# Tail of the last batch: the final normalised tile is finished and stored in two column halves, and the Pool engine's shift adds for the last batch are reordered

A Trainium2 kernel in raw Bass, reviewed for correctness before it was run.

## The reference

~~~python
import numpy as np
import jax
import jax.numpy as jnp
def _softmax(x, axis=-1):
    return jax.nn.softmax(x, axis=axis)
def _gelu(x):
    return jax.nn.gelu(x, approximate=True)
def _silu(x):
    return jax.nn.silu(x)
def _sigmoid(x):
    return jax.nn.sigmoid(x)
def _layernorm(x, axis=-1, eps=1e-05):
    m = jnp.mean(x, axis=axis, keepdims=True)
    v = jnp.var(x, axis=axis, keepdims=True)
    return (x - m) / jnp.sqrt(v + eps)
def _scatter_add(tgt, idx, src, axis=0):
    return tgt.at[idx].add(src)
def _segment_sum(src, seg, n):
    return jax.ops.segment_sum(src, seg, n)
kernel_name = 'mk_cond_seq_d1_seqx_r4_b5667f'
def setup_inputs(seed: int=0):
    np.random.seed(seed)
    _w = jnp.asarray
    def _rec_inputs():
        import jax
        import jax.numpy as jnp
        _rk = jax.random.key(seed)
        x = -1.528e-05 + 0.9999 * jax.random.normal(jax.random.fold_in(_rk, 1), (4, 512, 512), jnp.float32)
        _lenS = 512 - jax.random.randint(jax.random.fold_in(_rk, 7), (4,), 0, max(1, 512 // 4) + 1, jnp.int32)
        _lenS2 = 512 - jax.random.randint(jax.random.fold_in(_rk, 8), (4,), 0, max(1, 512 // 4) + 1, jnp.int32)
        itok_B_1_2 = jax.random.randint(jax.random.fold_in(_rk, 11), (4,), 1, 3, jnp.int32)
        return (x, itok_B_1_2)
    x, itok_B_1_2 = _rec_inputs()
    def _L0_cond_setup():
        import jax, jax.numpy as jnp
        import numpy as np
        B, S, H = (8, 512, 512)
        BN = 256
        E = 3
        LN_EPS = 1e-05
        key = jax.random.key(seed)
        ks = jax.random.split(key, 8)
        stream = jax.random.randint(ks[0], (B,), 0, E, dtype=jnp.int32)
        hidden_states = jax.random.normal(ks[1], (B, S, H), dtype=jnp.float32)
        W_down = jax.random.normal(ks[2], (E, H, BN), dtype=jnp.float32) * 0.02
        b_down = jnp.zeros((E, BN), dtype=jnp.float32)
        W_up = jax.random.normal(ks[3], (E, BN, H), dtype=jnp.float32) * 0.02
        b_up = jnp.zeros((E, H), dtype=jnp.float32)
        ln_w = jnp.ones((E, H), dtype=jnp.float32)
        ln_b = jnp.zeros((E, H), dtype=jnp.float32)
        return {'stream': stream, 'hidden_states': hidden_states, 'W_down': W_down, 'b_down': b_down, 'W_up': W_up, 'b_up': b_up, 'ln_w': ln_w, 'ln_b': ln_b}
    _L0_cond_all = _L0_cond_setup()
    _L0_cond_in = {k: v for k, v in _L0_cond_all.items() if k in ('W_down', 'b_down', 'W_up', 'b_up', 'ln_w', 'ln_b')}
    del _L0_cond_all
    return {'x': x, 'itok_B_1_2': itok_B_1_2, 'L0_cond_W_down': _L0_cond_in['W_down'], 'L0_cond_b_down': _L0_cond_in['b_down'], 'L0_cond_W_up': _L0_cond_in['W_up'], 'L0_cond_b_up': _L0_cond_in['b_up'], 'L0_cond_ln_w': _L0_cond_in['ln_w'], 'L0_cond_ln_b': _L0_cond_in['ln_b']}
def reference(x, itok_B_1_2, L0_cond_W_down, L0_cond_b_down, L0_cond_W_up, L0_cond_b_up, L0_cond_ln_w, L0_cond_ln_b):
    import jax
    import jax.numpy as jnp
    def _L0_cond_ref(stream, hidden_states, W_down, b_down, W_up, b_up, ln_w, ln_b):
        import jax, jax.numpy as jnp
        import numpy as np
        B, S, H = (8, 512, 512)
        BN = 256
        E = 3
        LN_EPS = 1e-05
        Wd = W_down[stream]
        bd = b_down[stream]
        Wu = W_up[stream]
        bu = b_up[stream]
        g = ln_w[stream]
        b = ln_b[stream]
        residual = hidden_states
        h = jnp.einsum('bsh,bhk->bsk', hidden_states, Wd) + bd[:, None, :]
        h = jax.nn.gelu(h, approximate=False)
        h = jnp.einsum('bsk,bkh->bsh', h, Wu) + bu[:, None, :]
        h = residual + h
        mean = jnp.mean(h, axis=-1, keepdims=True)
        var = jnp.mean(jnp.square(h - mean), axis=-1, keepdims=True)
        h = (h - mean) * jax.lax.rsqrt(var + LN_EPS)
        return h * g[:, None, :] + b[:, None, :]
    x = _L0_cond_ref(itok_B_1_2, x, L0_cond_W_down, L0_cond_b_down, L0_cond_W_up, L0_cond_b_up, L0_cond_ln_w, L0_cond_ln_b)
    return x
_drawn_inputs = setup_inputs
def setup_inputs(seed=0):
    import zlib
    import numpy as np
    out = dict(_drawn_inputs(seed))
    spreads = {'L0_cond_b_down': (0.0, 0.416),
     'L0_cond_b_up': (0.0, 0.1),
     'L0_cond_ln_w': (1.0, 0.2),
     'L0_cond_ln_b': (0.0, 0.1)}
    factors = {}
    for name, (base, spread) in spreads.items():
        noise = np.random.default_rng([zlib.crc32(name.encode()), seed]).standard_normal(out[name].shape)
        drawn = base * np.exp(spread * noise) if base else spread * noise
        out[name] = jnp.asarray(drawn.astype(out[name].dtype))
    for name, factor in factors.items():
        out[name] = (out[name] * factor).astype(out[name].dtype)
    return out
~~~

## The kernel before

This version passed the check below.

~~~python
from contextlib import ExitStack
import concourse.bass as bass
from concourse import mybir
F32 = mybir.dt.float32
F32R = mybir.dt.float32r
ACT = mybir.ActivationFunctionType
ALU = mybir.AluOpType
P = 128
WARM_UP_PRODUCTS = 8
EPS = 1e-5
def conditional_adapter_kernel(
    nc: bass.Bass,
    x_cols: bass.AP,
    expert_of_batch: bass.AP,
    weights: bass.AP,
    ln_rows: bass.AP,
    out: bass.AP,
):
    B, _, KT, S = x_cols.shape
    H = KT * P
    BN = (weights.shape[2] - KT) // (2 * KT * P + 1) * P
    JT = BN // P
    TT = S // P
    WD0 = JT + KT
    WU0 = WD0 + KT * BN
    WROW = WU0 + JT * H
    HALF = KT // 2
    assert WROW == weights.shape[2]
    out_rows = out.rearrange("b (p t) h -> b p t h", t=TT)
    with ExitStack() as ctx:
        def sb(name, shape, dt=F32):
            return ctx.enter_context(nc.sbuf_tensor(name, shape, dt))
        def sem(name):
            return ctx.enter_context(nc.semaphore(name))
        def pair(name):
            return [sem(f"{name}{p}") for p in range(2)]
        x_raw = sb("x_raw", [P, 2, KT, S])
        x_res = sb("x_res", [P, 2, KT, S])
        x_hi = sb("x_hi", [P, 2, KT, S], F32R)
        x_lo = sb("x_lo", [P, 2, KT, S], F32R)
        w_raw = sb("w_raw", [P, 2, WROW])
        wd_hi = sb("wd_hi", [P, 2, KT, BN], F32R)
        wd_lo = sb("wd_lo", [P, 2, KT, BN], F32R)
        wu_hi = sb("wu_hi", [P, 2, JT, H], F32R)
        wu_lo = sb("wu_lo", [P, 2, JT, H], F32R)
        hid_hi = sb("hid_hi", [P, 2, JT, S], F32R)
        hid_lo = sb("hid_lo", [P, 2, JT, S], F32R)
        ln_gb = sb("ln_gb", [P, 2, 2, H])
        result = sb("result", [P, 2, TT, H])
        stats = sb("stats", [P, 2, TT, 6])
        mean_var = sb("mean_var", [P, 2, TT, 2])
        var_eps = sb("var_eps", [P, 2, TT])
        rstd = sb("rstd", [P, 2, TT])
        minus_half = sb("minus_half", [P, TT])
        ident = sb("ident", [P, P])
        hid_ps = ctx.enter_context(nc.psum_tensor("hid_ps", [P, 2, JT, S], F32))
        y_ps = ctx.enter_context(nc.psum_tensor("y_ps", [P, TT, H], F32))
        def raw_wd(p, k0, k1):
            return w_raw[:, p, WD0 + k0 * BN:WD0 + k1 * BN].rearrange("q (k n) -> q k n", n=BN)
        def raw_wu(p, j0, j1):
            return w_raw[:, p, WU0 + j0 * H:WU0 + j1 * H].rearrange("q (j n) -> q j n", n=H)
        first_x_in = [sem(f"first_x_in{k}") for k in range(KT)]
        x_in = [[sem(f"x_in{p}{c}") for c in range(2)] for p in range(2)]
        first_wd_in = [sem(f"first_wd_in{c}") for c in range(2)]
        wd_in = pair("wd_in")
        wu_in = pair("wu_in")
        ln_in = pair("ln_in")
        stored = [[sem(f"stored{p}{c}") for c in range(2)] for p in range(2)]
        stored_last = [sem(f"stored_last{t}") for t in range(TT)]
        ident_zero = sem("ident_zero")
        ident_done = sem("ident_done")
        half_done = sem("half_done")
        x_hi_done = sem("x_hi_done")
        x_lo_done = sem("x_lo_done")
        x_res_done = sem("x_res_done")
        wd_hi_done = sem("wd_hi_done")
        wd_lo_done = sem("wd_lo_done")
        wu_hi_done = sem("wu_hi_done")
        wu_lo_done = [sem(f"wu_lo_done{j}") for j in range(JT)]
        first_x_hi_done = sem("first_x_hi_done")
        first_x_lo_done = sem("first_x_lo_done")
        first_wd_hi_done = sem("first_wd_hi_done")
        first_wd_lo_done = sem("first_wd_lo_done")
        hid_ps_done = sem("hid_ps_done")
        hid_hi_done = sem("hid_hi_done")
        hid_done = sem("hid_done")
        hid_lo_done = sem("hid_lo_done")
        res_placed = sem("res_placed")
        y_done = sem("y_done")
        stats_done = sem("stats_done")
        mean_done = sem("mean_done")
        var_done = sem("var_done")
        rstd_done = sem("rstd_done")
        centred = sem("centred")
        scaled = sem("scaled")
        norm_done = sem("norm_done")
        last_norm_done = sem("last_norm_done")
        def loaded(eng, semaphore, b):
            eng.wait_ge(semaphore, 16 * (b // 2 + 1))
        def x_loaded(eng, b, k):
            if b == 0:
                eng.wait_ge(first_x_in[k], 16)
            else:
                eng.wait_ge(x_in[b % 2][k // HALF], 16 * ((b + 1) // 2))
        block = ctx.enter_context(nc.Block())
        @block.sync
        def _(sp):
            def load_x(b, c):
                p = b % 2
                ks = slice(HALF * c, HALF * (c + 1))
                if b >= 2:
                    sp.wait_ge(x_res_done, KT * (b - 2) + HALF * (c + 1))
                    if b == 2:
                        sp.wait_ge(hid_ps_done, JT)
                    else:
                        sp.wait_ge(x_lo_done, KT * (b - 3) + HALF * (c + 1))
                sp.dma_start(x_raw[:, p, ks, :], x_cols[b, :, ks, :]).then_inc(x_in[p][c], 16)
            def row_of(e):
                return weights[bass.ds(e, 1), :, :].rearrange("e q n -> (e q) n")
            def load_wd(b, e):
                p = b % 2
                if b == 0:
                    mid = WD0 + BN
                    sp.dma_start(w_raw[:, 0, 0:mid], row_of(e)[:, 0:mid]).then_inc(first_wd_in[0], 16)
                    sp.dma_start(w_raw[:, 0, mid:WU0], row_of(e)[:, mid:WU0]).then_inc(first_wd_in[1], 16)
                    return
                if b >= 2:
                    sp.wait_ge(hid_done, JT * (b - 1))
                    if b > 2:
                        sp.wait_ge(wd_lo_done, 2 * (b - 2))
                sp.dma_start(w_raw[:, p, 0:WU0], row_of(e)[:, 0:WU0]).then_inc(wd_in[p], 16)
            def load_wu(b, e):
                p = b % 2
                if b >= 2:
                    for j in range(JT):
                        sp.wait_ge(wu_lo_done[j], b - 1)
                sp.dma_start(w_raw[:, p, WU0:WROW], row_of(e)[:, WU0:WROW]).then_inc(wu_in[p], 16)
            def load_ln(b, e):
                p = b % 2
                if b >= 2:
                    sp.wait_ge(norm_done, TT * (b - 1))
                sp.dma_start(ln_gb[:, p, :, :].rearrange("q a h -> q (a h)"),
                             ln_rows[bass.ds(e, 1), :].to_broadcast([P, 2 * H])).then_inc(ln_in[p], 16)
            def store(b):
                p = b % 2
                for t in range(0, TT, 2):
                    sp.wait_ge(norm_done, TT * b + t + 2)
                    sp.dma_start(out_rows[b, :, t:t + 2, :], result[:, p, t:t + 2, :]).then_inc(stored[p][t // 2], 16)
            def store_last():
                b, p = B - 1, (B - 1) % 2
                for t in range(TT):
                    if t < TT - 2:
                        sp.wait_ge(norm_done, TT * b + t + 1)
                    else:
                        sp.wait_ge(last_norm_done, t - TT + 3)
                    sp.dma_start(out_rows[b, :, t, :], result[:, p, t, :]).then_inc(stored_last[t], 16)
            def expert_of(b):
                return sp.value_load(expert_of_batch[0:1, b:b + 1], min_val=0, max_val=weights.shape[0] - 1)
            expert = [expert_of(0)]
            load_wd(0, expert[0])
            for k in range(HALF, KT):
                sp.dma_start(x_raw[:, 0, k, :], x_cols[0, :, k, :]).then_inc(first_x_in[k], 16)
            load_wu(0, expert[0])
            load_x(1, 0)
            load_x(1, 1)
            expert.append(expert_of(1))
            load_wd(1, expert[1])
            load_wu(1, expert[1])
            load_ln(0, expert[0])
            expert.append(expert_of(2))
            expert.append(expert_of(3))
            load_x(2, 0)
            load_x(2, 1)
            load_wd(2, expert[2])
            load_wu(2, expert[2])
            load_ln(1, expert[1])
            load_x(3, 0)
            load_x(3, 1)
            load_wd(3, expert[3])
            store(0)
            load_ln(2, expert[2])
            load_wu(3, expert[3])
            store(1)
            load_ln(3, expert[3])
            store(2)
            store_last()
            for c in range(2):
                sp.wait_ge(stored[0][c], 16 * (B // 2))
                sp.wait_ge(stored[1][c], 16 * (B // 2 - 1))
            for t in range(TT):
                sp.wait_ge(stored_last[t], 16)
        @block.gpsimd
        def _(pool):
            def lo_x(b, k):
                pool.wait_ge(x_hi_done, 2 * (b - 1) + k // 2 + 1)
                if b >= 2 and k == 0:
                    pool.wait_ge(hid_ps_done, JT * (b - 1))
                nc.gpsimd.tensor_tensor(x_lo[:, b % 2, k, :], x_raw[:, b % 2, k, :],
                                        x_hi[:, b % 2, k, :].bitcast(F32), ALU.subtract).then_inc(x_lo_done, 1)
            def lo_wd(b, c):
                pool.wait_ge(wd_hi_done, b)
                nc.gpsimd.tensor_tensor(wd_lo[:, b % 2, 2 * c:2 * c + 2, :], raw_wd(b % 2, 2 * c, 2 * c + 2),
                                        wd_hi[:, b % 2, 2 * c:2 * c + 2, :].bitcast(F32),
                                        ALU.subtract).then_inc(wd_lo_done, 1)
            def lo_wu(b, j):
                pool.wait_ge(wu_hi_done, b + 1)
                if b >= 2:
                    pool.wait_ge(y_done, TT * (b - 1))
                nc.gpsimd.tensor_tensor(wu_lo[:, b % 2, j, :], raw_wu(b % 2, j, j + 1)[:, 0, :],
                                        wu_hi[:, b % 2, j, :].bitcast(F32), ALU.subtract).then_inc(wu_lo_done[j], 1)
            def inverse_std(b, t0, t1):
                pool.wait_ge(var_done, TT * b + t1)
                nc.gpsimd.tensor_tensor(rstd[:, b % 2, t0:t1], var_eps[:, b % 2, t0:t1], minus_half[:, t0:t1],
                                        ALU.pow).then_inc(rstd_done, t1 - t0)
            def add_shift(b, t):
                p = b % 2
                pool.wait_ge(scaled, t + 1)
                nc.gpsimd.tensor_tensor(result[:, p, t, :], result[:, p, t, :], ln_gb[:, p, 1, :],
                                        ALU.add).then_inc(norm_done, 1)
            nc.gpsimd.memset(ident[:], 0.0).then_inc(ident_zero, 1)
            nc.gpsimd.memset(minus_half[:], -0.5).then_inc(half_done, 1)
            pool.wait_ge(ident_zero, 1)
            nc.gpsimd.affine_select(out=ident[:], in_=ident[:], compare_op=ALU.not_equal, fill=1.0, base=0,
                                    pattern=[[-1, P]], channel_multiplier=1).then_inc(ident_done, 1)
            pool.wait_ge(half_done, 1)
            pool.wait_ge(first_wd_hi_done, 1)
            nc.gpsimd.tensor_tensor(wd_lo[:, 0, :, P:BN], raw_wd(0, 0, KT)[:, :, P:BN],
                                    wd_hi[:, 0, :, P:BN].bitcast(F32), ALU.subtract).then_inc(first_wd_lo_done, 1)
            lo_wu(0, 0)
            for b in range(B):
                more = b + 1 < B
                if more:
                    lo_x(b + 1, 0)
                if b:
                    inverse_std(b - 1, 0, 2)
                if more:
                    lo_x(b + 1, 1)
                    lo_wd(b + 1, 0)
                if b:
                    inverse_std(b - 1, 2, TT)
                if more:
                    lo_wd(b + 1, 1)
                    lo_x(b + 1, 2)
                    lo_x(b + 1, 3)
                    lo_wu(b + 1, 0)
            for t in range(TT):
                inverse_std(B - 1, t, t + 1)
                if 1 <= t < TT - 1:
                    add_shift(B - 1, t - 1)
        @block.scalar
        def _(act):
            def hi_x(b, c):
                p = b % 2
                x_loaded(act, b, HALF * c)
                if b >= 2 and c == 0:
                    act.wait_ge(hid_ps_done, JT * (b - 1))
                nc.scalar.activation(x_hi[:, p, 2 * c:2 * c + 2, :], x_raw[:, p, 2 * c:2 * c + 2, :],
                                     ACT.Copy).then_inc(x_hi_done, 1)
            def wd_loaded(b):
                if b == 0:
                    act.wait_ge(first_wd_in[0], 16)
                    act.wait_ge(first_wd_in[1], 16)
                else:
                    act.wait_ge(wd_in[b % 2], 16 * ((b + 1) // 2))
            def hi_wd(b):
                p = b % 2
                wd_loaded(b)
                nc.scalar.activation(wd_hi[:, p, :, :], raw_wd(p, 0, KT), ACT.Copy).then_inc(wd_hi_done, 1)
            def first_hi_wd():
                wd_loaded(0)
                nc.scalar.activation(wd_hi[:, 0, :, P:BN], raw_wd(0, 0, KT)[:, :, P:BN],
                                     ACT.Copy).then_inc(first_wd_hi_done, 1)
            def hi_wu(b):
                p = b % 2
                loaded(act, wu_in[p], b)
                if b >= 2:
                    act.wait_ge(y_done, TT * (b - 1))
                nc.scalar.activation(wu_hi[:, p, :, :], raw_wu(p, 0, JT), ACT.Copy).then_inc(wu_hi_done, 1)
            def residual(b):
                p = b % 2
                wd_loaded(b)
                if b >= 2:
                    act.wait_ge(res_placed, TT * (b - 1))
                for k in range(KT):
                    x_loaded(act, b, k)
                    nc.scalar.activation(x_res[:, p, k, :], x_raw[:, p, k, :], ACT.Identity,
                                         bias=w_raw[:, p, JT + k:JT + k + 1]).then_inc(x_res_done, 1)
            def gelu(b, j):
                p = b % 2
                act.wait_ge(hid_ps_done, JT * b + j + 1)
                nc.scalar.activation(hid_hi[:, p, j, :], hid_ps[:, p, j, :], ACT.Gelu,
                                     bias=w_raw[:, p, j:j + 1]).then_inc(hid_hi_done, 1)
                nc.scalar.activation(hid_ps[:, p, j, :], hid_ps[:, p, j, :], ACT.Gelu,
                                     bias=w_raw[:, p, j:j + 1]).then_inc(hid_done, 1)
            def scale(b, t):
                p = b % 2
                act.wait_ge(rstd_done, TT * b + t + 1)
                act.wait_ge(centred, TT * b + t + 1)
                nc.scalar.activation(result[:, p, t, :], result[:, p, t, :], ACT.Copy,
                                     scale=rstd[:, p, t:t + 1]).then_inc(scaled, 1)
            for k in range(HALF):
                act.dma_start(x_raw[:, 0, k, :], x_cols[0, :, k, :]).then_inc(first_x_in[k], 16)
            def gelu_half(b, half, j):
                p = b % 2
                q = p if half == 0 else 1 - p
                tokens = slice(half * S // 2, (half + 1) * S // 2)
                act.wait_ge(hid_ps_done, JT * (b + half) + j + 1)
                nc.scalar.activation(hid_hi[:, p, j, tokens], hid_ps[:, q, j, 0:S // 2], ACT.Gelu,
                                     bias=w_raw[:, p, j:j + 1]).then_inc(hid_hi_done, 1)
                nc.scalar.activation(hid_ps[:, q, j, 0:S // 2], hid_ps[:, q, j, 0:S // 2], ACT.Gelu,
                                     bias=w_raw[:, p, j:j + 1]).then_inc(hid_done, 1)
            nc.scalar.preload_act_table(ACT.Gelu)
            first_hi_wd()
            residual(0)
            hi_wu(0)
            for b in range(B - 1):
                hi_x(b + 1, 0)
                if b == 0:
                    gelu(b, 0)
                    gelu(b, 1)
                    hi_wd(b + 1)
                    hi_x(b + 1, 1)
                    hi_wu(b + 1)
                else:
                    hi_wd(b + 1)
                    hi_x(b + 1, 1)
                    gelu(b, 0)
                    hi_wu(b + 1)
                    gelu(b, 1)
                residual(b + 1)
            for half in range(2):
                for j in range(JT):
                    gelu_half(B - 1, half, j)
            for t in range(TT - 2):
                scale(B - 1, t)
        @block.vector
        def _(dve):
            def first_split_x():
                for k in range(KT):
                    x_loaded(dve, 0, k)
                    nc.vector.tensor_copy(x_hi[:, 0, k, :], x_raw[:, 0, k, :]).then_inc(first_x_hi_done, 1)
                    dve.wait_ge(first_x_hi_done, k + 1)
                    nc.vector.tensor_tensor(x_lo[:, 0, k, :], x_raw[:, 0, k, :], x_hi[:, 0, k, :].bitcast(F32),
                                            ALU.subtract).then_inc(first_x_lo_done, 1)
            def lo_hidden(b, j):
                p = b % 2
                dve.wait_ge(hid_done, JT * b + j + 1)
                nc.vector.tensor_tensor(hid_lo[:, p, j, :], hid_ps[:, p, j, :], hid_hi[:, p, j, :].bitcast(F32),
                                        ALU.subtract).then_inc(hid_lo_done, 1)
            def lo_hidden_half(b, half, j):
                p = b % 2
                q = p if half == 0 else 1 - p
                tokens = slice(half * S // 2, (half + 1) * S // 2)
                dve.wait_ge(hid_done, JT * (b + half) + j + 1)
                nc.vector.tensor_tensor(hid_lo[:, p, j, tokens], hid_ps[:, q, j, 0:S // 2],
                                        hid_hi[:, p, j, tokens].bitcast(F32), ALU.subtract).then_inc(hid_lo_done, 1)
            def lo_wu(b, j):
                dve.wait_ge(wu_hi_done, b + 1)
                nc.vector.tensor_tensor(wu_lo[:, b % 2, j, :], raw_wu(b % 2, j, j + 1)[:, 0, :],
                                        wu_hi[:, b % 2, j, :].bitcast(F32), ALU.subtract).then_inc(wu_lo_done[j], 1)
            def tile_stats(b, t):
                dve.wait_ge(y_done, TT * b + t + 1)
                nc.vector.bn_stats(stats[:, b % 2, t, :], y_ps[:, t, :]).then_inc(stats_done, 1)
            def moments(b, t):
                n = TT * b + t + 1
                dve.wait_ge(stats_done, n)
                nc.vector.bn_aggr(mean_var[:, b % 2, t, :], stats[:, b % 2, t, :]).then_inc(mean_done, 1)
            def shift_var(b, t0, t1):
                dve.wait_ge(mean_done, TT * b + t1)
                nc.vector.tensor_scalar(var_eps[:, b % 2, t0:t1], mean_var[:, b % 2, t0:t1, 1], EPS, None,
                                        ALU.add).then_inc(var_done, t1 - t0)
            def centre(b, t):
                p = b % 2
                n = TT * b + t + 1
                dve.wait_ge(mean_done, n)
                if b >= 2:
                    dve.wait_ge(stored[p][t // 2], 16 * (b // 2))
                if t == 0:
                    loaded(dve, ln_in[p], b)
                nc.vector.scalar_tensor_tensor(out=result[:, p, t, :], in0=y_ps[:, t, :],
                                               scalar=mean_var[:, p, t, 0:1], in1=ln_gb[:, p, 0, :],
                                               op0=ALU.subtract, op1=ALU.mult).then_inc(centred, 1)
            def scale(b, t):
                p = b % 2
                n = TT * b + t + 1
                dve.wait_ge(rstd_done, n)
                dve.wait_ge(centred, n)
                done = last_norm_done if n > B * TT - 2 else norm_done
                nc.vector.scalar_tensor_tensor(out=result[:, p, t, :], in0=result[:, p, t, :],
                                               scalar=rstd[:, p, t:t + 1], in1=ln_gb[:, p, 1, :],
                                               op0=ALU.mult, op1=ALU.add).then_inc(done, 1)
            first_split_x()
            lo_wu(0, 1)
            for j in range(JT):
                lo_hidden(0, j)
            for b in range(B - 1):
                for t in range(0, TT, 2):
                    tile_stats(b, t)
                    tile_stats(b, t + 1)
                    moments(b, t)
                    moments(b, t + 1)
                    centre(b, t)
                    shift_var(b, t, t + 2)
                    centre(b, t + 1)
                if b + 1 < B - 1:
                    scale(b, 0)
                    lo_hidden(b + 1, 0)
                    scale(b, 1)
                    lo_wu(b + 1, 1)
                    lo_hidden(b + 1, 1)
                    scale(b, 2)
                    scale(b, 3)
                else:
                    lo_wu(b + 1, 1)
                    lo_hidden_half(b + 1, 0, 0)
                    lo_hidden_half(b + 1, 0, 1)
                    scale(b, 0)
                    lo_hidden_half(b + 1, 1, 0)
                    scale(b, 1)
                    scale(b, 2)
                    tile_stats(b + 1, 0)
                    moments(b + 1, 0)
                    shift_var(b + 1, 0, 1)
                    centre(b + 1, 0)
                    lo_hidden_half(b + 1, 1, 1)
                    scale(b, 3)
            b = B - 1
            for t in range(1, TT):
                tile_stats(b, t)
                moments(b, t)
                shift_var(b, t, t + 1)
                centre(b, t)
            scale(b, TT - 2)
            scale(b, TT - 1)
        @block.tensor
        def _(pe):
            def warm_up():
                pe.wait_ge(ident_done, 1)
                for _ in range(WARM_UP_PRODUCTS):
                    nc.tensor.matmul(y_ps[:, 0, 0:P], ident[:], ident[:], start=True, stop=True)
            def down_whole(b, j):
                for k in range(KT):
                    x_loaded(pe, b, k)
                    if k < 2:
                        pe.wait_ge(first_wd_in[k], 16)
                    last = nc.tensor.matmul(hid_ps[:, b % 2, j, :], raw_wd(b % 2, k, k + 1)[:, 0, j * P:(j + 1) * P],
                                            x_raw[:, b % 2, k, :], start=(k == 0), stop=(k == KT - 1))
                last.then_inc(hid_ps_done, 1)
            def down(b, j):
                p = b % 2
                cols = slice(j * P, (j + 1) * P)
                for k in range(KT):
                    if b == 0:
                        pe.wait_ge(first_wd_hi_done, 1)
                        pe.wait_ge(first_x_hi_done, k + 1)
                    elif j == 0:
                        pe.wait_ge(wd_hi_done, b)
                        pe.wait_ge(x_hi_done, 2 * (b - 1) + k // 2 + 1)
                    nc.tensor.matmul(hid_ps[:, p, j, :], wd_hi[:, p, k, cols], x_hi[:, p, k, :],
                                     start=(k == 0), stop=False)
                    if b == 0:
                        pe.wait_ge(first_x_lo_done, k + 1)
                    elif j == 0:
                        pe.wait_ge(x_lo_done, KT * (b - 1) + k + 1)
                    nc.tensor.matmul(hid_ps[:, p, j, :], wd_hi[:, p, k, cols], x_lo[:, p, k, :],
                                     start=False, stop=False)
                    if b == 0:
                        pe.wait_ge(first_wd_lo_done, 1)
                    elif j == 0 and k % 2 == 0:
                        pe.wait_ge(wd_lo_done, 2 * (b - 1) + k // 2 + 1)
                    last = nc.tensor.matmul(hid_ps[:, p, j, :], wd_lo[:, p, k, cols], x_hi[:, p, k, :],
                                            start=False, stop=(k == KT - 1))
                last.then_inc(hid_ps_done, 1)
            def down_half(b, half, j):
                p = b % 2
                q = p if half == 0 else 1 - p
                cols = slice(j * P, (j + 1) * P)
                tokens = slice(half * S // 2, (half + 1) * S // 2)
                for k in range(KT):
                    if (half, j) == (0, 0):
                        pe.wait_ge(wd_hi_done, b)
                        pe.wait_ge(x_hi_done, 2 * (b - 1) + k // 2 + 1)
                    nc.tensor.matmul(hid_ps[:, q, j, 0:S // 2], wd_hi[:, p, k, cols], x_hi[:, p, k, tokens],
                                     start=(k == 0), stop=False)
                    if (half, j) == (0, 0):
                        pe.wait_ge(x_lo_done, KT * (b - 1) + k + 1)
                    nc.tensor.matmul(hid_ps[:, q, j, 0:S // 2], wd_hi[:, p, k, cols], x_lo[:, p, k, tokens],
                                     start=False, stop=False)
                    if (half, j) == (0, 0) and k % 2 == 0:
                        pe.wait_ge(wd_lo_done, 2 * (b - 1) + k // 2 + 1)
                    last = nc.tensor.matmul(hid_ps[:, q, j, 0:S // 2], wd_lo[:, p, k, cols], x_hi[:, p, k, tokens],
                                            start=False, stop=(k == KT - 1))
                last.then_inc(hid_ps_done, 1)
            def place_residual(b, t):
                if b:
                    pe.wait_ge(centred, TT * (b - 1) + t + 1)
                for k in range(KT):
                    last = nc.tensor.matmul(y_ps[:, t, k * P:(k + 1) * P], x_res[:, b % 2, k, t * P:(t + 1) * P],
                                            ident[:], start=(k == 0), stop=False, is_transpose=True,
                                            skip_group_check=True)
                last.then_inc(res_placed, 1)
            def up(b, t, j):
                p = b % 2
                rows = slice(t * P, (t + 1) * P)
                n = JT * b + j + 1
                if b == B - 1 and t >= 2:
                    n += JT
                if t == 0 or (t == 2 and b == B - 1):
                    pe.wait_ge(hid_hi_done, n)
                    pe.wait_ge(wu_hi_done, b + 1)
                    pe.wait_ge(wu_lo_done[j], b + 1)
                nc.tensor.matmul(y_ps[:, t, :], hid_hi[:, p, j, rows], wu_hi[:, p, j, :],
                                 start=False, stop=False, skip_group_check=True)
                nc.tensor.matmul(y_ps[:, t, :], hid_hi[:, p, j, rows], wu_lo[:, p, j, :],
                                 start=False, stop=False, skip_group_check=True)
                if t == 0 or (t == 2 and b == B - 1):
                    pe.wait_ge(hid_lo_done, n)
                last = nc.tensor.matmul(y_ps[:, t, :], hid_lo[:, p, j, rows], wu_hi[:, p, j, :],
                                        start=False, stop=(j == JT - 1), skip_group_check=True)
                if j == JT - 1:
                    last.then_inc(y_done, 1)
            warm_up()
            for b in range(B - 1):
                if b == 0:
                    down_whole(b, 0)
                else:
                    down(b, 0)
                down(b, 1)
                pe.wait_ge(x_res_done, KT * (b + 1))
                for t in range(TT):
                    place_residual(b, t)
                for t, j in [(0, 0), (1, 0), (0, 1), (1, 1), (2, 0), (2, 1), (3, 0), (3, 1)]:
                    up(b, t, j)
            b = B - 1
            down_half(b, 0, 0)
            down_half(b, 0, 1)
            down_half(b, 1, 0)
            pe.wait_ge(x_res_done, KT * (b + 1))
            place_residual(b, 0)
            place_residual(b, 1)
            up(b, 0, 0)
            up(b, 0, 1)
            down_half(b, 1, 1)
            up(b, 1, 0)
            up(b, 1, 1)
            place_residual(b, 2)
            place_residual(b, 3)
            for t in (2, 3):
                for j in range(JT):
                    up(b, t, j)
def kernel(x, itok_B_1_2, L0_cond_W_down, L0_cond_b_down, L0_cond_W_up, L0_cond_b_up, L0_cond_ln_w, L0_cond_ln_b):
    import numpy as np
    import concourse.bacc as bacc
    from concourse.bass_utils import run_bass_kernel_spmd
    x = np.asarray(x)
    B, S, H = x.shape
    E, _, BN = L0_cond_W_down.shape
    kt, jt, tt = H // P, BN // P, S // P
    by_partition = lambda a, n: np.asarray(a).reshape(E, n, P, -1).transpose(0, 2, 1, 3).reshape(E, P, -1)
    arrays = {
        "x_cols": np.ascontiguousarray(x.reshape(B, P, tt, kt, P).transpose(0, 4, 3, 2, 1).reshape(B, P, kt, S)),
        "expert_of_batch": np.ascontiguousarray(np.asarray(itok_B_1_2).reshape(1, B)),
        "weights": np.concatenate([by_partition(L0_cond_b_down, jt), by_partition(L0_cond_b_up, kt),
                                   by_partition(L0_cond_W_down, kt), by_partition(L0_cond_W_up, jt)], axis=2),
        "ln_rows": np.concatenate([np.asarray(L0_cond_ln_w), np.asarray(L0_cond_ln_b)], axis=1),
    }
    nc = bacc.Bacc("TRN2", target_bir_lowering=False, num_devices=1)
    ins = [nc.dram_tensor(name, a.shape, mybir.dt.from_np(a.dtype), kind="ExternalInput").ap()
           for name, a in arrays.items()]
    out = nc.dram_tensor("out", (B, S, H), F32, kind="ExternalOutput").ap()
    conditional_adapter_kernel(nc, *ins, out)
    r = run_bass_kernel_spmd(nc, [arrays], core_ids=[0])
    return r.results[0]["out"]
~~~

## The change

The change shortens the end of the kernel. The last token tile of the last batch is scaled and shifted in two halves of H on the Vector engine, and each half is stored by its own DMA once it is ready, so the first store overlaps the second half's arithmetic. On the Pool engine, the shift add of each of the last batch's first two tiles now directly follows that tile's own inverse standard deviation, so those tiles can be stored sooner.

~~~diff
--- before.py
+++ after.py
@@ -148,8 +148,14 @@
                     sp.dma_start(out_rows[b, :, t:t + 2, :], result[:, p, t:t + 2, :]).then_inc(stored[p][t // 2], 16)
             def store_last():
                 b, p = B - 1, (B - 1) % 2
                 for t in range(TT):
+                    if t == TT - 1:
+                        for c in range(2):
+                            h = slice(c * H // 2, (c + 1) * H // 2)
+                            sp.wait_ge(last_norm_done, 2 + c)
+                            sp.dma_start(out_rows[b, :, t, h], result[:, p, t, h]).then_inc(stored_last[t], 16)
+                        continue
                     if t < TT - 2:
                         sp.wait_ge(norm_done, TT * b + t + 1)
                     else:
                         sp.wait_ge(last_norm_done, t - TT + 3)
@@ -187,9 +193,9 @@
             for c in range(2):
                 sp.wait_ge(stored[0][c], 16 * (B // 2))
                 sp.wait_ge(stored[1][c], 16 * (B // 2 - 1))
             for t in range(TT):
-                sp.wait_ge(stored_last[t], 16)
+                sp.wait_ge(stored_last[t], 32 if t == 3 else 16)
         @block.gpsimd
         def _(pool):
             def lo_x(b, k):
                 pool.wait_ge(x_hi_done, 2 * (b - 1) + k // 2 + 1)
@@ -244,10 +250,10 @@
                     lo_x(b + 1, 3)
                     lo_wu(b + 1, 0)
             for t in range(TT):
                 inverse_std(B - 1, t, t + 1)
-                if 1 <= t < TT - 1:
-                    add_shift(B - 1, t - 1)
+                if t < TT - 2:
+                    add_shift(B - 1, t)
         @block.scalar
         def _(act):
             def hi_x(b, c):
                 p = b % 2
@@ -430,9 +436,15 @@
                 moments(b, t)
                 shift_var(b, t, t + 1)
                 centre(b, t)
             scale(b, TT - 2)
-            scale(b, TT - 1)
+            dve.wait_ge(rstd_done, TT * B)
+            dve.wait_ge(centred, TT * B)
+            for c in range(2):
+                h = slice(c * H // 2, (c + 1) * H // 2)
+                nc.vector.scalar_tensor_tensor(out=result[:, 1, 3, h], in0=result[:, 1, 3, h],
+                                               scalar=rstd[:, 1, 3:4], in1=ln_gb[:, 1, 1, h],
+                                               op0=ALU.mult, op1=ALU.add).then_inc(last_norm_done, 1)
         @block.tensor
         def _(pe):
             def warm_up():
                 pe.wait_ge(ident_done, 1)
~~~

## The check

The check is the build for the chip, then a run in the instruction-level simulator with its race detector on. The run must end, and the outputs must be finite and agree with the reference within bounds. The ways it can end:

A. it passes
B. a data race: two accesses to the same memory (SBUF, PSUM or DRAM) that nothing orders, a PSUM bank conflict among them
C. a semaphore race: a wait that different increments can meet, or an increment or clear that is not ordered with a wait and can change what the wait sees
D. deadlock or hang: instructions wait on each other for ever, whether the build finds the cycle, the simulator stops, or the run times out
E. NaN or inf turns up in an output or on the way
F. wrong values: finite, but they differ from the reference by more than the check allows
G. a read of memory that was never written or still holds another tile's data, or an access out of bounds
H. the build refuses the kernel: no space, an operand or instruction that the hardware rules do not allow, or a check of the builder such as low-precision accumulation
I. the chip stops the program with an error

## The review, before the run

Sizes: B=4, TT=4, KT=4, JT=2. The last batch is b=3, p=1.

**Split of the last tile.**
- `scale(b, TT - 2)` has n=15 > 14, so it raises `last_norm_done` to 1. The two halves raise it to 2 and 3. SP waits for 1 at t=2, then for `2 + c` = 2 and 3. Only DVE increments this semaphore, in order. Safe.
- The inline halves wait `rstd_done` ≥ 16 and `centred` ≥ 16, the same values that `scale(3, 3)` used. The hard-coded `result[:, 1, 3, h]`, `rstd[:, 1, 3:4]` and `ln_gb[:, 1, 1, h]` match p=1, t=3. The halves 0:256 and 256:512 cover H.
- `stored_last[3]` receives 16 from each of two DMAs. Its only wait is for the full total of 32, so no partial count is relied on. Safe.
- The two DMAs write disjoint columns of `out_rows[3, :, 3, :]`. Safe.

**Deadlock on Pool.** The new order is inv(0), add(0), inv(1), add(1), inv(2), inv(3).
- add(0) needs ACT `scale(3,0)`, which needs `rstd_done` ≥ 13 and `centred` ≥ 13. add(1) needs 14 and 14.
- Both `rstd` values come from earlier Pool instructions. DVE reaches `centre(3,1)` without waiting on an add. There is no cycle.

**Data of the Pool add.** `ln_gb` for b=3 is waited for by DVE at `centre(3,0)` and carried on through `centred` and `scaled`. The in-place updates of `result` by DVE, ACT and Pool are chained by the same semaphores. Safe.

**`norm_done`, the place that deserves least trust.** Two engines increment it. DVE gives 12 through `scale(0..2, t)`, and Pool gives the 13th and 14th through `add_shift(3, 0)` and `add_shift(3, 1)`. SP's threshold waits are sound only if all twelve DVE increments precede Pool's first.

DVE's order at the end of b=2 is `scale(2,0)`, …, `scale(2,2)`, `tile_stats(3,0)`, `moments`, `shift_var(3,0,1)`, `centre(3,0)`, `lo_hidden_half(3,1,1)`, `scale(2,3)`. So `var_done`=13 and `centred`=13 are both reached before `scale(2,3)`.

Before the change, `add_shift(3,0)` came after `inverse_std(3,1,2)`, which waits `var_done` ≥ 14. That value comes from `shift_var(3,1,2)`, issued on DVE after `scale(2,3)`. That incidental wait put the 12th increment before the 13th.

Now `add_shift(3,0)` follows `inverse_std(3,0,1)`, which needs only `var_done` ≥ 13. Its other wait is `scaled` ≥ 1, from ACT `scale(3,0)`. ACT's predecessors are:
- `centred` ≥ 13, from before `scale(2,3)`;
- `rstd_done` ≥ 13, from Pool;
- `gelu_half(3,1,1)`, which waits `hid_ps_done` ≥ 10 from PE. PE's waits up to there reach back only to `hid_lo_done` = 8 and earlier `centred` values.

None of these passes through `scale(2,3)`. After `hid_done`=10, DVE runs `lo_hidden_half(3,1,1)` and `scale(2,3)` while ACT runs `scale(3,0)` and Pool then runs the add.

With DVE at 11, Pool's increment could make 12. In `store(2)` at t=2, SP waits `norm_done` ≥ 12 and sends `result[:, 0, 2:4, :]`. Either `scale(2,3)` or `add_shift(3,0)` can meet that wait. If it is the latter, tile 3 of batch 2 is stored before its scale and shift.

By rough timing DVE usually wins: about 1 µs for its two instructions, against ACT's 512-column pass followed by Pool's slower two-input add. Values are therefore likely right in a run, but nothing orders the increments, and a race detector should object. The waits for 13 and 14 remain sound, because `add_shift(3,1)` follows `var_done` ≥ 14.

**Build and numerics.** The operand forms are the same as in the old `scale`, only narrower. The arithmetic is unchanged.

Chances: A 9%, B 8%, C 78%, D 1%, E 0.5%, F 1.5%, G 0.5%, H 1%, I 0.5%.

Forecast: C

## The result

The version failed with a semaphore race.

~~~text
SemaphoreRace: SP (I-203) waits for semaphore $151 norm_done >= 12, which can be met by DVE (I-585) (incremented it to 11), DVE (I-600) (incremented it to 12) and also by DVE (I-585) (incremented it to 11), Pool (I-296) (incremented it to 13): on hardware the wait may pass after either.
~~~

## The repair

A later version passed the same check. Against the failing version:

~~~diff
--- before.py
+++ after.py
@@ -93,6 +93,7 @@
         rstd_done = sem("rstd_done")
         centred = sem("centred")
         scaled = sem("scaled")
+        shifted = sem("shifted")
         norm_done = sem("norm_done")
         last_norm_done = sem("last_norm_done")
         def loaded(eng, semaphore, b):
@@ -156,7 +157,7 @@
                             sp.dma_start(out_rows[b, :, t, h], result[:, p, t, h]).then_inc(stored_last[t], 16)
                         continue
                     if t < TT - 2:
-                        sp.wait_ge(norm_done, TT * b + t + 1)
+                        sp.wait_ge(shifted, t + 1)
                     else:
                         sp.wait_ge(last_norm_done, t - TT + 3)
                     sp.dma_start(out_rows[b, :, t, :], result[:, p, t, :]).then_inc(stored_last[t], 16)
@@ -222,7 +223,7 @@
                 p = b % 2
                 pool.wait_ge(scaled, t + 1)
                 nc.gpsimd.tensor_tensor(result[:, p, t, :], result[:, p, t, :], ln_gb[:, p, 1, :],
-                                        ALU.add).then_inc(norm_done, 1)
+                                        ALU.add).then_inc(shifted, 1)
             nc.gpsimd.memset(ident[:], 0.0).then_inc(ident_zero, 1)
             nc.gpsimd.memset(minus_half[:], -0.5).then_inc(half_done, 1)
             pool.wait_ge(ident_zero, 1)
~~~

## Which parts matter

Each of these was run through the same check:

- only the part of the repair at lines 96 to 96 (from `norm_done = sem("norm_done")`) of the failing version: failed with a semaphore race, as before
- the repair without its part at lines 159 to 159 (from `sp.wait_ge(norm_done, TT * b + t + 1)`) of the failing version: deadlocked ("DeadlockException: Deadlock detected! / simulate(): machine quiescent with 5 timeline(s) still parked — deadlock: /   core 0 I-1044: parked on SemWait { wait: SyncWait { sync_type: semaphore, id: 97, ant_name: Some("barrier_Pool_Activation_PE_DVE_SP_release"), wait_mode: sem_ge_imm, wait_value: Some(1), wait_reg: None }, receive_overhead_ns: 4 }")
- the repair without its part at lines 225 to 225 (from `ALU.add).then_inc(norm_done, 1)`) of the failing version: failed with a semaphore race, as before

## Why

**What is shared.** `norm_done` is raised by two engines. `scale(b, t)` on DVE raises it for b = 0, 1, 2, which makes 4 × 3 = 12 increments. `add_shift(B - 1, t)` on Pool raises it for t = 0 and 1, the 13th and 14th by intention. The only wait for 12 is in `store(2)` at t=2, `sp.wait_ge(norm_done, TT * b + t + 2)` with 8 + 2 + 2. It guards the store of tiles 2 and 3 of batch 2.

**The message, counted out.** The DVE increment to 11 is `scale(2, 2)`, and the one to 12 is `scale(2, 3)`. The Pool increment to 13 is Pool's first, `add_shift(3, 0)`. The checker says that after 11 either of the last two can supply the twelfth count.

**Why nothing orders them.** At the end of its b=2 trip, DVE issues `scale(2, 2)`, then `tile_stats`, `moments`, `shift_var` and `centre` for tile 0 of batch 3, then `lo_hidden_half(3, 1, 1)`, and only then `scale(2, 3)`. So `var_done` and `centred` both reach 13 before `scale(2, 3)` has run.

Pool needs `var_done` ≥ 13 for `inverse_std(3, 0, 1)`. ACT's `scale(3, 0)` needs `rstd_done` ≥ 13 and `centred` ≥ 13. Pool's add then needs `scaled` ≥ 1. No wait on this chain goes through `scale(2, 3)`.

**What the change removed.** In the earlier version `add_shift(B - 1, t - 1)` first ran after `inverse_std(3, 1, 2)`, which waits for `var_done` ≥ 14. DVE produces that count after `scale(2, 3)`. The wait was there for the variance, yet it also kept the 12th increment ahead of the 13th. That version had both engines on `norm_done` and passed. The new lines `if t < TT - 2:` and `add_shift(B - 1, t)` lose this order.

**The repair.** Pool now raises `shifted`, and `store_last` waits for `sp.wait_ge(shifted, t + 1)` at t = 0 and 1. `norm_done` has DVE alone as its source, with 12 increments. The wait for 12 can be met only once `scale(2, 3)` has finished, and the waits for 1 and 2 only by Pool's two adds in order. This cures the fault and does not merely quiet the check.

**The parts.** Declaring the semaphore alone leaves the race. With the store's wait moved but Pool still raising `norm_done`, the race is reported as before.

With Pool moved but the store's wait left, the run deadlocks. In code order, SP's wait in `store_last` at t=0 asks `norm_done` for 13. DVE's twelve increments lie before that point, Pool's two adds now raise `shifted`, and DVE's last-batch increments go to `last_norm_done`. No thirteenth increment exists. This is a wait without a source and not a ring of waiters. The printed line shows one timeline parked at a barrier release, which fits engines that have finished and wait for SP. The message does not name SP's wait. Both edits are therefore needed together, and both need the declaration.

**Unrelated lines.** The two-half finish of the last tile, its two stores and `32 if t == 3 else 16` stay unchanged in the passing version.

**Not settled.** No run shows how often Pool would win. Returning Pool to its old order while keeping the half split should also remove the race; this was not run.

## On a chip

It can do harm on a chip: if Pool's add finishes before `scale(2, 3)`, SP can store tile 3 of batch 2 without its scale and shift, or while they are being written, and the output is then silently wrong. This rests on the code and on the Trainium skill's page "Trainium Architecture — The Big Picture", by which engines run in parallel and are ordered only through semaphores. In the printed run DVE's increment came first, and nothing shown tells how often it would lose.

## The review in hindsight

The forecast was right, and it named the same wait and the same pair of increments as the tool.

The deciding step was to compare the threshold that gates Pool's first add in the two versions: "Before the change, `add_shift(3,0)` came after `inverse_std(3,1,2)`, which waits `var_done` ≥ 14", against "Now `add_shift(3,0)` follows `inverse_std(3,0,1)`, which needs only `var_done` ≥ 13."

It placed both values against `scale(2,3)` in DVE's program order. It also followed ACT's and PE's waits back to see whether any other chain restored the order, which closed the remaining way for the change to be safe.

Its estimate that DVE usually wins agrees with the message, where DVE made 12 and Pool made 13. It rightly kept the letter on the missing order and not on wrong values.

## What to carry to other kernels

When two engines increment one semaphore by 1 each time, a wait for less than the full total stands for particular increments if all of those are ordered before any other increment; list the increments by engine and find the wait that enforces this. When work is moved earlier on one engine, look at what its old position waited for, since a wait placed for data may also have been ordering the counts. Giving each engine its own semaphore keeps one engine's increments from meeting a wait meant for the other's, but the increment and every wait for it must move together: moving only the increment deadlocked here, and moving only the wait left the race.
